# A change to a kernel

A Trainium2 kernel in Tile for eight cores. Each change is traced through the code before it is run; then its result is given, and at the end why.

## The inputs

From the reference program:

~~~python
kernel_name = 'mk_adaln_d1_jaxref_r4_345ef3'
~~~

The reference program's inputs, by name, type and shape, before any split over the cores:

~~~text
L0_attn_x: bfloat16 [16, 512, 256]
L0_attn_w_qkv: bfloat16 [256, 768]
L0_attn_w_proj: bfloat16 [256, 256]
L0_attn_b_proj: bfloat16 [256]
L0_ffn_router_weight: bfloat16 [16, 256]
L0_ffn_router_bias: bfloat16 [16]
L0_ffn_w_gate: bfloat16 [16, 128, 256]
L0_ffn_w_up: bfloat16 [16, 128, 256]
L0_ffn_w_down: bfloat16 [16, 256, 128]
L0_c: bfloat16 [16, 256]
L0_wmod: bfloat16 [256, 1536]
~~~

## The kernel

This version passes the check below.

~~~python
from contextlib import ExitStack
import numpy as np
import concourse.tile as tile
from concourse import mybir
F32 = mybir.dt.float32
BF = mybir.dt.bfloat16
ALU = mybir.AluOpType
AF = mybir.ActivationFunctionType
SHARD = ("core_a", "core_b", "hbm")
GROUPS = [list(range(8))]
NB, S, D, H, E = 2, 512, 256, 16, 16
def input_shard_spec():
    return {
        "L0_attn_x": (SHARD, None, None),
        "L0_c": (SHARD, None),
        "L0_ffn_w_gate": (SHARD, None, None),
        "L0_ffn_w_up": (SHARD, None, None),
        "L0_ffn_w_down": (SHARD, None, None),
    }
def _trig():
    inv = (1.0 / np.float32(10000.0) ** (np.arange(0, 16, 2, dtype=np.float32) / np.float32(16))).astype(np.float32)
    ang = (np.arange(S, dtype=np.float32)[None, :] * inv[:, None]).astype(np.float32)
    c, s = np.cos(ang), np.sin(ang)
    return np.tile(np.concatenate([c, c, s, s], 0), (4, 1)).astype(np.float32)
def _fold():
    r = np.arange(128)
    return ((r[:, None] // 32 == r[None, :] // 32) & (r[:, None] % 16 == r[None, :] % 16)).astype(np.float32)
CHUNKS = [(0, 0), (0, 1), (1, 0), (1, 1)]
def kernel(tc, ins, outs):
    nc = tc.nc
    V, G, A, T = nc.vector, nc.gpsimd, nc.scalar, nc.tensor
    x_in, c_in = ins["L0_attn_x"], ins["L0_c"]
    out = outs[0]
    out_v = out[:, :, :].rearrange("(r b) (c t p) f -> b c t r (p f)", b=2, c=2, t=2, p=128)
    npbf = mybir.dt.np(BF)
    trig_d = nc.inline_tensor(_trig(), name="trig_tab")
    fold_d = nc.inline_tensor(_fold().astype(npbf), name="fold_tab")
    id_d = nc.inline_tensor(np.eye(128, dtype=np.float32), name="ident_tab")
    idb_d = nc.inline_tensor(np.eye(128).astype(npbf), name="identb_tab")
    with ExitStack() as ctx:
        cst = ctx.enter_context(tc.tile_pool(name="cst", bufs=1))
        wrk = ctx.enter_context(tc.tile_pool(name="wrk", bufs=2))
        ppool = ctx.enter_context(tc.tile_pool(name="ppool", bufs=12))
        mw = ctx.enter_context(tc.tile_pool(name="mw", bufs=2))
        dram = ctx.enter_context(tc.tile_pool(name="dram", bufs=1, space=tile.bass.MemoryType.DRAM))
        ps = ctx.enter_context(tc.psum_pool(name="ps", bufs=1))
        xt = [cst.tile([128, 4, D], BF, name=f"xt{b}") for b in range(NB)]
        ct = cst.tile([128, 2, 2], BF, name="ct")
        idf = cst.tile([128, 128], F32, name="idf")
        wmod = cst.tile([128, 2, 1536], BF, name="wmod")
        wqkv = cst.tile([128, 2, 768], BF, name="wqkv")
        trig = cst.tile([128, S], F32, name="trig")
        fold = cst.tile([128, 128], BF, name="fold")
        wmod_v = ins["L0_wmod"][:, :].rearrange("(k p) n -> p k n", p=128)
        wqkv_v = ins["L0_attn_w_qkv"][:, :].rearrange("(k p) n -> p k n", p=128)
        x0_v = x_in[0].rearrange("(t p) f -> p t f", p=128)
        for b in range(NB):
            A.dma_start(out=ct[:, :, b], in_=c_in[b].rearrange("(k p) -> p k", p=128))
        for t2 in range(2):
            nc.sync.dma_start(out=xt[0][:, 2 * t2:2 * t2 + 2], in_=x0_v[:, 2 * t2:2 * t2 + 2])
        A.dma_start(out=wmod[:, :, 0:512], in_=wmod_v[:, :, 0:512])
        nc.sync.dma_start(out=wqkv[:, :, 0:512], in_=wqkv_v[:, :, 0:512])
        idb = cst.tile([128, 128], BF, name="idb")
        nc.sync.dma_start(out=idb[:], in_=idb_d[:, :])
        A.dma_start(out=trig[:], in_=trig_d[:, :])
        nc.sync.dma_start(out=fold[:], in_=fold_d[:, :])
        nc.sync.dma_start(out=idf[:], in_=id_d[:, :])
        nc.sync.dma_start(out=xt[1][:], in_=x_in[1].rearrange("(t p) f -> p t f", p=128))
        nc.sync.dma_start(out=wmod[:, :, 512:1536], in_=wmod_v[:, :, 512:1536])
        nc.sync.dma_start(out=wqkv[:, :, 512:768], in_=wqkv_v[:, :, 512:768])
        wg = cst.tile([128, 2, D], BF, name="wg")
        nc.sync.dma_start(out=wg[:], in_=ins["L0_ffn_w_gate"][:, :, :].rearrange("e i h -> i e h"))
        wu = cst.tile([128, 2, D], BF, name="wu")
        nc.sync.dma_start(out=wu[:], in_=ins["L0_ffn_w_up"][:, :, :].rearrange("e i h -> i e h"))
        wd = cst.tile([128, 2, 2, 128], BF, name="wd")
        for j in range(2):
            nc.sync.dma_start(out=wd[:, j], in_=ins["L0_ffn_w_down"][j].rearrange("(k p) i -> p k i", p=128))
        wproj = cst.tile([128, 2, D], BF, name="wproj")
        nc.sync.dma_start(out=wproj[:], in_=ins["L0_attn_w_proj"][:, :].rearrange("(k p) n -> p k n", p=128))
        bproj = cst.tile([128, D], BF, name="bproj")
        nc.sync.dma_start(out=bproj[:], in_=ins["L0_attn_b_proj"][:].partition_broadcast(128))
        rw = cst.tile([16, D], BF, name="rw")
        nc.sync.dma_start(out=rw[:], in_=ins["L0_ffn_router_weight"][:, :])
        rbias = cst.tile([128, E], BF, name="rbias")
        nc.sync.dma_start(out=rbias[:], in_=ins["L0_ffn_router_bias"][:].partition_broadcast(128))
        wmine = cst.tile([128, 2, 6, 128], BF, name="wmine")
        wall = cst.tile([128, 8, 2, 6, 128], BF, name="wall")
        wall_f = wall[:].rearrange("p r j q i -> p r (j q i)")
        ev = {bc: [dram.tile([8, 128, D], BF, name=f"ev{bc[0]}{bc[1]}{t}") for t in range(2)] for bc in CHUNKS}
        cc = ctx.enter_context(tc.collective(replica_groups=GROUPS, sems=9,
                                             shared_outs=[wall_f] + [t[:] for bc in CHUNKS for t in ev[bc]]))
        wz = cst.tile([128, 512], BF, name="wz")
        V.memset(wz[:], 0.0)
        wps = ps.tile([128, 512], F32, tag="b7", name="wps")
        for i in range(20):
            T.matmul(wps[:], lhsT=wz[:, 0:128], rhs=wz[:], start=True, stop=True)
        mhalf = cst.tile([128, 4], F32, name="mhalf")
        G.memset(mhalf[:], -0.5)
        onesf = cst.tile([128, 128], F32, name="onesf")
        G.memset(onesf[:], 1.0)
        s64 = cst.tile([128, 128], BF, name="s64")
        G.memset(s64[:], 1.0 / 64)
        modT = cst.tile([128, 12, 2], F32, name="modT")
        def layernorm_stats(src4, n, nm):
            st = wrk.tile([128, n, 6], F32, tag=f"st{n}", name=f"st_{nm}")
            mv = wrk.tile([128, n, 2], F32, tag=f"mv{n}", name=f"mv_{nm}")
            rs = wrk.tile([128, n], F32, tag=f"rs{n}", name=f"rs_{nm}")
            for t in range(n):
                V.bn_stats(st[:, t], src4[:, t])
                V.bn_aggr(mv[:, t], st[:, t])
            V.tensor_scalar(rs[:], mv[:, :, 1], 1e-5, None, ALU.add)
            G.tensor_tensor(rs[:], rs[:], mhalf[:, :n], ALU.pow)
            return mv, rs
        parts = cst.tile([128, 2, 3, 2], BF, name="parts")
        def silu_parts():
            th = cst.tile([128, 4], F32, name="th")
            sc = cst.tile([128, 2, 2], F32, name="sc")
            r1 = cst.tile([128, 2, 2], F32, name="r1")
            ctf = ct[:, :, :].rearrange("p k b -> p (k b)")
            A.activation(th[:], ctf, AF.Tanh, scale=0.5)
            rot = rotated_weights()
            next(rot)
            V.tensor_scalar(th[:], th[:], 0.5, 0.5, ALU.mult, ALU.add)
            next(rot)
            V.tensor_mul(sc[:].rearrange("p k b -> p (k b)"), th[:], ctf)
            next(rot)
            V.tensor_copy(parts[:, :, 0], sc[:])
            next(rot)
            V.tensor_sub(r1[:], sc[:], parts[:, :, 0])
            next(rot)
            V.tensor_copy(parts[:, :, 1], r1[:])
            next(rot)
            V.tensor_sub(parts[:, :, 2], r1[:], parts[:, :, 1])
        def modulation(kinds):
            k0, n = kinds[0], len(kinds)
            mps = ps.tile([128, 2 * n, 3, 2], F32, tag="b4", name=f"mps{k0}")
            for i in range(2 * n):
                col = k0 * 256 + i * 128
                for k in range(2):
                    T.matmul(mps[:, i].rearrange("p a b -> p (a b)"), lhsT=wmod[:, k, col:col + 128],
                             rhs=parts[:, k].rearrange("p a b -> p (a b)"), start=k == 0, stop=k == 1)
            V.tensor_reduce(modT[:, 2 * k0:2 * k0 + 2 * n], mps[:].rearrange("p i a b -> p i b a"),
                            mybir.AxisListType.X, ALU.add)
            for i in (1, 4):
                if i in kinds:
                    V.tensor_scalar(modT[:, 2 * i:2 * i + 2], modT[:, 2 * i:2 * i + 2], 1.0, None, ALU.add)
            for i in (2, 5):
                if i in kinds:
                    g = modT[:, 2 * i:2 * i + 2]
                    mag, sgn = (wrk.tile([128, 2, 2], F32, tag=f"{n}", name=f"{n}{i}") for n in ("mag", "sgn"))
                    V.tensor_scalar(sgn[:], g, 0.0, 0.5, ALU.is_ge, ALU.subtract)
                    V.scalar_tensor_tensor(mag[:], g, -1.0, g, ALU.mult, ALU.max)
                    V.tensor_scalar(mag[:], mag[:], 0.25, 2.0, ALU.max, ALU.mult)
                    V.tensor_mul(g, mag[:], sgn[:])
        wqk = cst.tile([128, 2, 32, 32], BF, name="wqk")
        wv4 = wqkv[:, :, 0:512].rearrange("p k (h d) -> p k h d", d=16)
        hT, QT, KT, VV = [], [], [], []
        etag, enum = [0], ["b4", "b5", "b6", "b7"]
        def etile(shape, dt, name):
            etag[0] = (etag[0] + 1) % len(enum)
            return ps.tile(shape, dt, tag=enum[etag[0]], name=name)
        def rotated_weights():
            for k in range(2):
                yield V.tensor_copy(wqk[:, k, :, 0:16], wv4[:, k])
                yield V.tensor_scalar(wqk[:, k, :, 16:24], wv4[:, k, :, 8:16], -1.0, None, ALU.mult)
                yield V.tensor_copy(wqk[:, k, :, 24:32], wv4[:, k, :, 0:8])
        def normed(b, mv, rs):
            hn = wrk.tile([128, 4, D], BF, tag="hn", name=f"hn{b}", bufs=1)
            for t in range(4):
                V.tensor_scalar(hn[:, t], xt[b][:, t], mv[:, t, 0:1], rs[:, t:t + 1], ALU.subtract, ALU.mult)
            return hn
        def project_h(b, hn):
            ht = cst.tile([128, 2, S], BF, name=f"hT{b}")
            for f in range(2):
                pt = etile([128, 4, 128], BF, f"pt{b}{f}")
                for t in range(4):
                    T.transpose(pt[:, t], hn[:, t, f * 128:(f + 1) * 128], idb[:])
                dst = ht[:, f].rearrange("p (t q) -> p t q", t=4)
                if f == 0:
                    A.activation(dst, pt[:], AF.Identity, scale=modT[:, 2 + f, b:b + 1], bias=modT[:, f, b:b + 1])
                else:
                    V.tensor_scalar(dst, pt[:], modT[:, 2 + f, b:b + 1], modT[:, f, b:b + 1], ALU.mult, ALU.add)
            hT.append(ht)
            QT.append(cst.tile([128, 4, S], BF, name=f"QT{b}"))
            KT.append(cst.tile([128, 4, S], BF, name=f"KT{b}"))
        def project_qk(b, g):
            ht = hT[b]
            for qk in range(2):
                p1 = etile([128, S], F32, f"pq{b}{g}{qk}")
                hh = qk * 16 + g * 4
                for k in range(2):
                    T.matmul(p1[:], lhsT=wqk[:, k, hh:hh + 4, :].rearrange("p h d -> p (h d)"),
                             rhs=ht[:, k], start=k == 0, stop=k == 1)
                if qk == 1:
                    V.tensor_mul(KT[b][:, g], p1[:], trig[:])
                else:
                    aq = wrk.tile([128, S], BF, tag="aq", name=f"aq{b}{g}")
                    V.tensor_mul(aq[:], p1[:], trig[:])
                    p2 = etile([128, S], F32, f"pf{b}{g}")
                    T.matmul(p2[:], lhsT=fold[:], rhs=aq[:], start=True, stop=True)
                    A.copy(QT[b][:, g], p2[:])
        def project_v(b):
            ht = hT[b]
            vt = cst.tile([128, 4, H, 17], BF, name=f"V{b}")
            G.memset(vt[:, :, :, 16:17], 1.0)
            for t2 in range(2):
                p1 = etile([128, 2, D], F32, f"pv{b}{t2}")
                for t in range(2):
                    q0 = (t2 * 2 + t) * 128
                    for k in range(2):
                        T.matmul(p1[:, t], lhsT=ht[:, k, q0:q0 + 128], rhs=wqkv[:, k, 512:768],
                                 start=k == 0, stop=k == 1)
                A.copy(vt[:, t2 * 2:t2 * 2 + 2, :, 0:16], p1[:].rearrange("p t (h d) -> p t h d", d=16))
            VV.append(vt)
        gaw, gbb, bgs = [], [], []
        x1 = [cst.tile([128, 4, D], F32, name=f"x1_{b}") for b in range(NB)]
        def gates(b):
            gp = etile([128, 2, D], F32, f"gp{b}")
            for i, kind in enumerate((2, 5)):
                for f in range(2):
                    dg = wrk.tile([128, 128], F32, tag="dg", name=f"dg{b}{i}{f}")
                    V.tensor_scalar(dg[:], idf[:], modT[:, 2 * kind + f, b:b + 1], None, ALU.mult)
                    T.matmul(gp[:, i, f * 128:(f + 1) * 128], lhsT=onesf[:], rhs=dg[:], start=True, stop=True)
            g2 = cst.tile([128, 2, D], F32, name=f"gate{b}")
            A.copy(g2[:], gp[:])
            wp = cst.tile([128, 2, D], BF, name=f"wp{b}")
            for k in range(2):
                V.tensor_mul(wp[:, k], wproj[:, k], g2[:, 0])
            bg = wrk.tile([128, D], F32, tag="bg", name=f"bg{b}")
            V.tensor_mul(bg[:], bproj[:], g2[:, 0])
            bgc = cst.tile([128, D], BF, name=f"bgc{b}")
            G.tensor_copy(bgc[:], bg[:])
            G.tensor_sub(bg[64:128], bg[64:128], bgc[64:128])
            G.tensor_copy(bgc[64:128], bg[64:128])
            bgs.append(bgc)
            gaw.append(wp)
            gbb.append(g2)
        def weights():
            for j in range(2):
                for part in range(2):
                    p1 = etile([128, 3, 128], BF, f"pw{j}{part}")
                    for n in range(3):
                        q = part * 3 + n
                        src = (wg[:, j, (q % 2) * 128:(q % 2 + 1) * 128] if q < 2 else
                               wu[:, j, (q % 2) * 128:(q % 2 + 1) * 128] if q < 4 else wd[:, j, q % 2])
                        T.transpose(p1[:, n], src, idb[:])
                    V.tensor_copy(wmine[:, j, part * 3:part * 3 + 3], p1[:])
            inc = cc.remote_dma_broadcast_einops(wall_f, wmine[:].rearrange("p j q i -> p (j q i)"),
                                                 remote_sem=cc.sems[0], repeat="R p f -> S p R f")
            cc.wait_inc(cc.sems[0], inc, acquire=[wall_f])
        rwT = cst.tile([128, 2, E], F32, name="rwT")
        rbias_f = cst.tile([128, E], F32, name="rbias_f")
        gs8 = cst.tile([128, 2, 8], F32, name="gs8")
        G.memset(gs8[:], -1e30)
        def router_weights():
            p1 = etile([128, 2, E], BF, "prw")
            for f in range(2):
                T.transpose(p1[:, f], rw[:, f * 128:(f + 1) * 128], idb[0:16, 0:16])
            V.tensor_copy(rwT[:], p1[:])
            V.tensor_copy(rbias_f[:], rbias[:])
        h2b, cbc, P, where = {}, {}, {}, {}
        recs = cst.tile([128, 8, H], F32, name="recs")
        def bursts_of(c):
            if c == 0:
                return [[(0, 0, 256, 0), (1, 128, 128, 256)]]
            return [[(0, 256, 256, 0), (1, 256, 256, 256)], [(2, 256, 256, 0), (3, 384, 128, 256)]]
        for c in range(2):
            for n, bu in enumerate(bursts_of(c)):
                for kt, q0, nq, off in bu:
                    where[c, kt] = (n, q0, off)
        def scores(b, c, g):
            for n, bu in enumerate(bursts_of(c)):
                used = bu[-1][3] + bu[-1][2]
                s = pS.tile([128, 4, 512], F32, tag="s", name=f"s{b}{c}{g}{n}")
                for kt, q0, nq, off in bu:
                    for i in range(4):
                        T.matmul(s[:, i, off:off + nq], lhsT=KT[b][32 * i:32 * i + 32, g, kt * 128:(kt + 1) * 128],
                                 rhs=QT[b][32 * i:32 * i + 32, g, q0:q0 + nq], start=True, stop=True)
                p = ppool.tile([128, 4, 512], BF, tag="P", name=f"P{b}{c}{g}{n}")
                A.activation(p[:, :, :used], s[:, :, :used], AF.Exp, scale=0.25)
                for kt, q0, nq, off in bu:
                    if kt >= 2 * c:
                        d = off + kt * 128 - q0
                        G.affine_select(p[:, :, d:d + 128], p[:, :, d:d + 128], [[0, 4], [1, 128]],
                                        ALU.is_ge, 0.0, base=0, channel_multiplier=-1)
                P[b, c, g, n] = p
        def chain(b, c):
            hf = wrk.tile([128, 2, 256], F32, tag="h2f", name=f"h2f{b}{c}")
            hb = wrk.tile([128, 2, 256], BF, tag="h2b", name=f"h2b{b}{c}", bufs=4)
            sg = wrk.tile([128, 2, E], F32, tag="r_sg", name=f"r_sg{b}{c}")
            for tt in range(2):
                qt = 2 * c + tt
                mt = f"b{4 + tt}"
                pv = ps.tile([128, H, 17], F32, tag=mt, name=f"pv{b}{qt}")
                for h in range(H):
                    g, i = divmod(h, 4)
                    for kt in range(qt + 1):
                        n, q0, off = where[c, kt]
                        d = off + qt * 128 - q0
                        T.matmul(pv[:, h], lhsT=P[b, c, g, n][:, i, d:d + 128], rhs=VV[b][:, kt, h],
                                 start=kt == 0, stop=kt == qt)
                rec = recs[:, 4 * b + qt]
                V.reciprocal(rec, pv[:, :, 16])
                o = wrk.tile([128, H, 16], BF, tag="o", name=f"o{b}{qt}")
                V.tensor_mul(o[:], pv[:, :, 0:16], rec.unsqueeze(2).to_broadcast([128, H, 16]))
                ot_ps = ps.tile([128, 2, 128], BF, tag=mt, name=f"otp{b}{qt}")
                of = o[:].rearrange("p h d -> p (h d)")
                for f in range(2):
                    T.transpose(ot_ps[:, f], of[:, f * 128:(f + 1) * 128], idb[:])
                ot = wrk.tile([128, 2, 128], BF, tag="ot", name=f"ot{b}{qt}")
                A.copy(ot[:], ot_ps[:])
                pj = ps.tile([128, 1, D], F32, tag=mt, name=f"pj{b}{qt}")
                T.matmul(pj[:, 0], lhsT=idb[:], rhs=xt[b][:, qt], start=True, stop=False)
                T.matmul(pj[:, 0], lhsT=s64[:], rhs=bgs[b][:], start=False, stop=False)
                for f in range(2):
                    T.matmul(pj[:, 0], lhsT=ot[:, f], rhs=gaw[b][:, f], start=False, stop=f == 1)
                mv, rs = layernorm_stats(pj, 1, f"f{b}{qt}")
                A.copy(x1[b][:, qt], pj[:, 0])
                h2n = wrk.tile([128, D], F32, tag="h2n", name=f"h2n{b}{qt}")
                V.tensor_scalar(h2n[:], pj[:, 0], mv[:, 0, 0:1], rs[:, 0:1], ALU.subtract, ALU.mult)
                hp = ps.tile([128, 2, 128], F32, tag=mt, name=f"hp{b}{qt}")
                for f in range(2):
                    T.transpose(hp[:, f], h2n[:, f * 128:(f + 1) * 128], idf[:])
                for f in range(2):
                    A.activation(hf[:, f, tt * 128:(tt + 1) * 128], hp[:, f], AF.Identity,
                                 scale=modT[:, 8 + f, b:b + 1], bias=modT[:, 6 + f, b:b + 1])
                lp = ps.tile([128, E], F32, tag=mt, name=f"lp{b}{qt}")
                for f in range(2):
                    T.matmul(lp[:], lhsT=hf[:, f, tt * 128:(tt + 1) * 128], rhs=rwT[:, f], start=f == 0, stop=f == 1)
                A.activation(sg[:, tt], lp[:], AF.Exp, scale=-1.0)
                G.tensor_copy(hb[:, :, tt * 128:(tt + 1) * 128], hf[:, :, tt * 128:(tt + 1) * 128])
            h2b[b, c] = hb
            def small(shape, nm, dt=F32):
                return wrk.tile(shape, dt, tag=f"r_{nm}", name=f"r_{nm}{b}{c}")
            V.tensor_scalar(sg[:], sg[:], 1.0, None, ALU.add)
            V.reciprocal(sg[:], sg[:])
            ss = small([128, 8, 4], "ss")
            V.tensor_add(ss[:].rearrange("p (t g) d -> p t (g d)", t=2), sg[:],
                         rbias_f[:].unsqueeze(1).to_broadcast([128, 2, E]))
            mx, s3 = small([128, 8, 2], "mx"), small([128, 8, 3], "s3")
            V.tensor_tensor(mx[:], ss[:, :, 0:2], ss[:, :, 2:4], ALU.max)
            V.tensor_add(s3[:, :, 0:2], ss[:, :, 0:2], ss[:, :, 2:4])
            V.tensor_add(s3[:, :, 2:3], mx[:, :, 0:1], mx[:, :, 1:2])
            V.tensor_reduce(gs8[:, :, 0:4], s3[:].rearrange("p (t g) d -> p t g d", t=2), mybir.AxisListType.X, ALU.max)
            g8, t8 = small([128, 2, 8], "g8"), small([128, 2, 8], "t8")
            pen, mk = small([128, 2, 4], "pen"), small([128, 2, E], "mk")
            wr, wsum = small([128, 2, E], "wr"), small([128, 2], "ws")
            for tt in range(2):
                V.max(g8[:, tt], gs8[:, tt])
            for tt in range(2):
                V.tensor_scalar(pen[:, tt], gs8[:, tt, 0:4], g8[:, tt, 1:2], -1e9, ALU.is_lt, ALU.mult)
            V.tensor_add(mk[:].rearrange("p t (g d) -> p (t g) d", d=4), ss[:],
                         pen[:].rearrange("p t g -> p (t g)").unsqueeze(2).to_broadcast([128, 8, 4]))
            for tt in range(2):
                V.max(t8[:, tt], mk[:, tt])
            for tt in range(2):
                V.scalar_tensor_tensor(wr[:, tt], mk[:, tt], t8[:, tt, 3:4], sg[:, tt], ALU.is_ge, ALU.mult,
                                       accum_out=wsum[:, tt:tt + 1])
            V.tensor_scalar(wsum[:], wsum[:], 1e-20, None, ALU.add)
            V.reciprocal(wsum[:], wsum[:])
            wb = small([128, 2, E], "wb", BF)
            for tt in range(2):
                V.tensor_scalar(wb[:, tt], wr[:, tt], wsum[:, tt:tt + 1], 1.25, ALU.mult, ALU.mult)
            cd = dram.tile([16, 256], BF, name=f"cd{b}{c}")
            for tt in range(2):
                nc.sync.dma_start(out=cd[:, tt * 128:(tt + 1) * 128].rearrange("e p -> p e"), in_=wb[:, tt])
            cb = mw.tile([128, E, 256], BF, tag="cb", name=f"cb{b}{c}", bufs=2)
            nc.sync.dma_start(out=cb[:].rearrange("p e q -> p (e q)"),
                              in_=cd[:].rearrange("e q -> (e q)").partition_broadcast(128))
            cbc[b, c] = cb
        def moe(b, c, slots, acc_tag):
            hb, cb = h2b[b, c], cbc[b, c]
            acc = ps.tile([128, 2, D], F32, tag=acc_tag, name=f"acc{b}{c}")
            e = 0
            while e < E:
                slot = slots(e)
                n, gp, up = slot
                for q, dst in enumerate((gp, up)):
                    for j in range(n):
                        for k in range(2):
                            T.matmul(dst[:, j * 256:(j + 1) * 256], lhsT=wall[:, (e + j) // 2, (e + j) % 2, q * 2 + k],
                                     rhs=hb[:, k], start=k == 0, stop=k == 1)
                w = n * 256
                tn = mw.tile([128, 512], F32, tag="tn", name=f"tn{b}{c}{e}")
                A.activation(tn[:, :w], gp, AF.Tanh, scale=0.5)
                a1 = mw.tile([128, 512], F32, tag="a1", name=f"a1{b}{c}{e}")
                V.scalar_tensor_tensor(a1[:, :w], tn[:, :w], 1.0, gp, ALU.add, ALU.mult)
                a2 = mw.tile([128, 512], BF, tag="a2", name=f"a2{b}{c}{e}", bufs=3)
                V.tensor_mul(a2[:, :w], a1[:, :w], up)
                a3 = mw.tile([128, 512], BF, tag="a3", name=f"a3{b}{c}{e}", bufs=3)
                G.tensor_mul(a3[:, :w], a2[:, :w], cb[:, e:e + n].rearrange("p e q -> p (e q)"))
                for j in range(n):
                    for tt in range(2):
                        T.matmul(acc[:, tt], lhsT=a3[:, j * 256 + tt * 128:j * 256 + (tt + 1) * 128],
                                 rhs=wall[:, (e + j) // 2, (e + j) % 2, 4:6].rearrange("p a i -> p (a i)"),
                                 start=(e == 0 and j == 0 and tt == 0), stop=(e + j == E - 1), skip_group_check=True)
                e += n
            yt = wrk.tile([128, 2, D], F32, tag="yt", name=f"yt{b}{c}", bufs=1)
            V.tensor_mul(yt[:], acc[:], gbb[b][:, 1:2].to_broadcast([128, 2, D]))
            mo = wrk.tile([128, 2, D], BF, tag="mo", name=f"mo{b}{c}", bufs=4)
            V.tensor_add(mo[:], yt[:], x1[b][:, 2 * c:2 * c + 2])
            for tt in range(2):
                e, sem = ev[b, c][tt], cc.sems[1 + 2 * CHUNKS.index((b, c)) + tt]
                inc = cc.remote_dma_broadcast_einops(e[:], mo[:, tt], remote_sem=sem, repeat="R p f -> S R p f")
                cc.wait_inc(sem, inc, acquire=[e[:]])
                nc.sync.dma_start(out=out_v[b, c, tt], in_=e[:].rearrange("r p f -> r (p f)"))
        def one_bank(e):
            t = ps.tile([128, 512], F32, tag="b6", name=f"gu{nc.get_next_instruction_name()}")
            return 1, t[:, 0:256], t[:, 256:512]
        with tc.manual_schedule(engines={mybir.EngineType.DVE}):
            st0 = layernorm_stats(xt[0], 4, "a0")
            silu_parts()
            hn0 = normed(0, *st0)
            modulation([0, 1])
            project_h(0, hn0)
            st1 = layernorm_stats(xt[1], 4, "a1")
        psS = ExitStack()
        pS = psS.enter_context(tc.psum_pool(name="pS", bufs=1))
        for g in range(4):
            project_qk(0, g)
            scores(0, 0, g)
        project_v(0)
        modulation([2, 3, 4, 5])
        gates(0)
        weights()
        router_weights()
        enum[:] = ["b6", "b7"]
        project_h(1, normed(1, *st1))
        for g in range(4):
            project_qk(1, g)
            scores(0, 1, g)
            if g == 1:
                chain(0, 0)
        project_v(1)
        gates(1)
        for g in range(4):
            scores(1, 0, g)
        chain(0, 1)
        for g in range(4):
            scores(1, 1, g)
        chain(1, 0)
        chain(1, 1)
        psS.close()
        pW = ctx.enter_context(tc.psum_pool(name="pW", bufs=1, reuse_waits="tile"))
        turn = [0]
        def two_banks(late):
            def slots(e):
                turn[0] = (turn[0] + 1) % (3 if late else 2)
                pool, a = ((ps, 4), (pW, 0), (pW, 2))[turn[0] if late else 1 + turn[0]]
                g, u = (pool.tile([128, 512], F32, tag=f"{'b' if pool is ps else 'w'}{a + i}",
                                  name=f"gu{i}{nc.get_next_instruction_name()}") for i in range(2))
                return 2, g[:], u[:]
            return slots
        moe(0, 0, lambda e: one_bank(e) if e < 8 else two_banks(False)(e), "b7")
        moe(0, 1, two_banks(False), "b6")
        moe(1, 0, two_banks(True), "b7")
        moe(1, 1, two_banks(True), "b6")
~~~

## The check

Each version is built for the chip and then run in the instruction-level simulator with its race detector on. The run must end, and the outputs must be finite and agree with the reference within bounds. A version can fail by a data race, a semaphore race, a deadlock, NaN or inf, wrong values, a read of memory that it has not written, or a refusal by the build. The simulator fills memory that was never written with NaN and refuses most reads of bytes that still belong to an earlier tile. Tile gives a tile its slot at its first write; tiles of one tag take their slots in the order in which the code first writes them, while other ready work may be reordered; a deadlock over slots is found when the kernel is built. The race detector takes semaphore waits and drains, with what follows from them, as order. Queue order serves between TensorE's matmuls and transposes, except in the row-tile case below; on another engine it does not order a compute instruction's write after an earlier compute instruction's read, whatever the distance. It also counts as data races, when nothing orders them, two engines on one PSUM bank and 32-partition quadrant, reads included; two matmuls from different row tiles of one tiling mode into one bank and quadrant; and two Pool instructions in which different Q7 cores both read or both write the same 16 partitions, the cores being counted from each operand's start partition. A wait on an engine's compute instruction covers its earlier compute instructions. Most reads of SBUF or PSUM bytes last written under another tensor's name are refused, padding included.

## Change 1, to the kernel above

~~~diff
--- before.py
+++ after.py
@@ -31,7 +31,7 @@
     V, G, A, T = nc.vector, nc.gpsimd, nc.scalar, nc.tensor
     x_in, c_in = ins["L0_attn_x"], ins["L0_c"]
     out = outs[0]
-    out_v = out[:, :, :].rearrange("(r b) (c t p) f -> b c t r (p f)", b=2, c=2, t=2, p=128)
+    out_v = out[:, :, :].rearrange("(r b) (c t p) f -> b c t p r f", b=2, c=2, t=2, p=128)
     npbf = mybir.dt.np(BF)
     trig_d = nc.inline_tensor(_trig(), name="trig_tab")
     fold_d = nc.inline_tensor(_fold().astype(npbf), name="fold_tab")
@@ -40,7 +40,7 @@
     with ExitStack() as ctx:
         cst = ctx.enter_context(tc.tile_pool(name="cst", bufs=1))
         wrk = ctx.enter_context(tc.tile_pool(name="wrk", bufs=2))
-        ppool = ctx.enter_context(tc.tile_pool(name="ppool", bufs=12))
+        ppool = ctx.enter_context(tc.tile_pool(name="ppool", bufs=15))
         mw = ctx.enter_context(tc.tile_pool(name="mw", bufs=2))
         dram = ctx.enter_context(tc.tile_pool(name="dram", bufs=1, space=tile.bass.MemoryType.DRAM))
         ps = ctx.enter_context(tc.psum_pool(name="ps", bufs=1))
@@ -86,12 +86,13 @@
         wmine = cst.tile([128, 2, 6, 128], BF, name="wmine")
         wall = cst.tile([128, 8, 2, 6, 128], BF, name="wall")
         wall_f = wall[:].rearrange("p r j q i -> p r (j q i)")
-        ev = {bc: [dram.tile([8, 128, D], BF, name=f"ev{bc[0]}{bc[1]}{t}") for t in range(2)] for bc in CHUNKS}
+        ev = {(b, c): [cst.tile([128, 8, D], BF, name=f"ev{b}{c}{t}") if b == 1 else
+                       dram.tile([8, 128, D], BF, name=f"ev{b}{c}{t}") for t in range(2)] for b, c in CHUNKS}
         cc = ctx.enter_context(tc.collective(replica_groups=GROUPS, sems=9,
                                              shared_outs=[wall_f] + [t[:] for bc in CHUNKS for t in ev[bc]]))
         wz = cst.tile([128, 512], BF, name="wz")
         V.memset(wz[:], 0.0)
-        wps = ps.tile([128, 512], F32, tag="b7", name="wps")
+        wps = ps.tile([128, 512], F32, tag="acc", name="wps")
         for i in range(20):
             T.matmul(wps[:], lhsT=wz[:, 0:128], rhs=wz[:], start=True, stop=True)
         mhalf = cst.tile([128, 4], F32, name="mhalf")
@@ -133,7 +134,7 @@
             V.tensor_sub(parts[:, :, 2], r1[:], parts[:, :, 1])
         def modulation(kinds):
             k0, n = kinds[0], len(kinds)
-            mps = ps.tile([128, 2 * n, 3, 2], F32, tag="b4", name=f"mps{k0}")
+            mps = ps.tile([128, 2 * n, 3, 2], F32, tag="x", name=f"mps{k0}", bufs=3)
             for i in range(2 * n):
                 col = k0 * 256 + i * 128
                 for k in range(2):
@@ -155,10 +156,8 @@
         wqk = cst.tile([128, 2, 32, 32], BF, name="wqk")
         wv4 = wqkv[:, :, 0:512].rearrange("p k (h d) -> p k h d", d=16)
         hT, QT, KT, VV = [], [], [], []
-        etag, enum = [0], ["b4", "b5", "b6", "b7"]
         def etile(shape, dt, name):
-            etag[0] = (etag[0] + 1) % len(enum)
-            return ps.tile(shape, dt, tag=enum[etag[0]], name=name)
+            return ps.tile(shape, dt, tag="x", name=name, bufs=3)
         def rotated_weights():
             for k in range(2):
                 yield V.tensor_copy(wqk[:, k, :, 0:16], wv4[:, k])
@@ -258,7 +257,7 @@
                 T.transpose(p1[:, f], rw[:, f * 128:(f + 1) * 128], idb[0:16, 0:16])
             V.tensor_copy(rwT[:], p1[:])
             V.tensor_copy(rbias_f[:], rbias[:])
-        h2b, cbc, P, where = {}, {}, {}, {}
+        h2b, cbc, cb_dma, P, where = {}, {}, {}, {}, {}
         recs = cst.tile([128, 8, H], F32, name="recs")
         def bursts_of(c):
             if c == 0:
@@ -268,32 +267,35 @@
             for n, bu in enumerate(bursts_of(c)):
                 for kt, q0, nq, off in bu:
                     where[c, kt] = (n, q0, off)
+        sturn = [0]
         def scores(b, c, g):
-            for n, bu in enumerate(bursts_of(c)):
-                used = bu[-1][3] + bu[-1][2]
-                s = pS.tile([128, 4, 512], F32, tag="s", name=f"s{b}{c}{g}{n}")
-                for kt, q0, nq, off in bu:
-                    for i in range(4):
-                        T.matmul(s[:, i, off:off + nq], lhsT=KT[b][32 * i:32 * i + 32, g, kt * 128:(kt + 1) * 128],
-                                 rhs=QT[b][32 * i:32 * i + 32, g, q0:q0 + nq], start=True, stop=True)
-                p = ppool.tile([128, 4, 512], BF, tag="P", name=f"P{b}{c}{g}{n}")
-                A.activation(p[:, :, :used], s[:, :, :used], AF.Exp, scale=0.25)
-                for kt, q0, nq, off in bu:
-                    if kt >= 2 * c:
-                        d = off + kt * 128 - q0
-                        G.affine_select(p[:, :, d:d + 128], p[:, :, d:d + 128], [[0, 4], [1, 128]],
-                                        ALU.is_ge, 0.0, base=0, channel_multiplier=-1)
-                P[b, c, g, n] = p
+            for hp in range(2):
+                for n, bu in enumerate(bursts_of(c)):
+                    used = bu[-1][3] + bu[-1][2]
+                    sturn[0] ^= 1
+                    s = pS.tile([128, 2, 512], F32, tag=f"s{sturn[0]}", name=f"s{b}{c}{g}{hp}{n}")
+                    for kt, q0, nq, off in bu:
+                        for i in range(2):
+                            r = 64 * hp + 32 * i
+                            T.matmul(s[:, i, off:off + nq], lhsT=KT[b][r:r + 32, g, kt * 128:(kt + 1) * 128],
+                                     rhs=QT[b][r:r + 32, g, q0:q0 + nq], start=True, stop=True)
+                    p = ppool.tile([128, 2, 512], BF, tag="P", name=f"P{b}{c}{g}{hp}{n}")
+                    A.activation(p[:, :, :used], s[:, :, :used], AF.Exp, scale=0.25)
+                    for kt, q0, nq, off in bu:
+                        if kt >= 2 * c:
+                            d = off + kt * 128 - q0
+                            G.affine_select(p[:, :, d:d + 128], p[:, :, d:d + 128], [[0, 2], [1, 128]],
+                                            ALU.is_ge, 0.0, base=0, channel_multiplier=-1)
+                    P[b, c, 2 * g + hp, n] = p
         def chain(b, c):
             hf = wrk.tile([128, 2, 256], F32, tag="h2f", name=f"h2f{b}{c}")
             hb = wrk.tile([128, 2, 256], BF, tag="h2b", name=f"h2b{b}{c}", bufs=4)
             sg = wrk.tile([128, 2, E], F32, tag="r_sg", name=f"r_sg{b}{c}")
             for tt in range(2):
                 qt = 2 * c + tt
-                mt = f"b{4 + tt}"
-                pv = ps.tile([128, H, 17], F32, tag=mt, name=f"pv{b}{qt}")
+                pv = ps.tile([128, H, 17], F32, tag="x", bufs=3, name=f"pv{b}{qt}")
                 for h in range(H):
-                    g, i = divmod(h, 4)
+                    g, i = divmod(h, 2)
                     for kt in range(qt + 1):
                         n, q0, off = where[c, kt]
                         d = off + qt * 128 - q0
@@ -303,13 +305,13 @@
                 V.reciprocal(rec, pv[:, :, 16])
                 o = wrk.tile([128, H, 16], BF, tag="o", name=f"o{b}{qt}")
                 V.tensor_mul(o[:], pv[:, :, 0:16], rec.unsqueeze(2).to_broadcast([128, H, 16]))
-                ot_ps = ps.tile([128, 2, 128], BF, tag=mt, name=f"otp{b}{qt}")
+                ot_ps = ps.tile([128, 2, 128], BF, tag="x", bufs=3, name=f"otp{b}{qt}")
                 of = o[:].rearrange("p h d -> p (h d)")
                 for f in range(2):
                     T.transpose(ot_ps[:, f], of[:, f * 128:(f + 1) * 128], idb[:])
                 ot = wrk.tile([128, 2, 128], BF, tag="ot", name=f"ot{b}{qt}")
-                A.copy(ot[:], ot_ps[:])
-                pj = ps.tile([128, 1, D], F32, tag=mt, name=f"pj{b}{qt}")
+                V.tensor_copy(ot[:], ot_ps[:])
+                pj = ps.tile([128, 1, D], F32, tag="x", bufs=3, name=f"pj{b}{qt}")
                 T.matmul(pj[:, 0], lhsT=idb[:], rhs=xt[b][:, qt], start=True, stop=False)
                 T.matmul(pj[:, 0], lhsT=s64[:], rhs=bgs[b][:], start=False, stop=False)
                 for f in range(2):
@@ -318,13 +320,13 @@
                 A.copy(x1[b][:, qt], pj[:, 0])
                 h2n = wrk.tile([128, D], F32, tag="h2n", name=f"h2n{b}{qt}")
                 V.tensor_scalar(h2n[:], pj[:, 0], mv[:, 0, 0:1], rs[:, 0:1], ALU.subtract, ALU.mult)
-                hp = ps.tile([128, 2, 128], F32, tag=mt, name=f"hp{b}{qt}")
+                hp = ps.tile([128, 2, 128], F32, tag="x", bufs=3, name=f"hp{b}{qt}")
                 for f in range(2):
                     T.transpose(hp[:, f], h2n[:, f * 128:(f + 1) * 128], idf[:])
                 for f in range(2):
                     A.activation(hf[:, f, tt * 128:(tt + 1) * 128], hp[:, f], AF.Identity,
                                  scale=modT[:, 8 + f, b:b + 1], bias=modT[:, 6 + f, b:b + 1])
-                lp = ps.tile([128, E], F32, tag=mt, name=f"lp{b}{qt}")
+                lp = ps.tile([128, E], F32, tag="x", bufs=3, name=f"lp{b}{qt}")
                 for f in range(2):
                     T.matmul(lp[:], lhsT=hf[:, f, tt * 128:(tt + 1) * 128], rhs=rwT[:, f], start=f == 0, stop=f == 1)
                 A.activation(sg[:, tt], lp[:], AF.Exp, scale=-1.0)
@@ -364,49 +366,56 @@
             cd = dram.tile([16, 256], BF, name=f"cd{b}{c}")
             for tt in range(2):
                 nc.sync.dma_start(out=cd[:, tt * 128:(tt + 1) * 128].rearrange("e p -> p e"), in_=wb[:, tt])
-            cb = mw.tile([128, E, 256], BF, tag="cb", name=f"cb{b}{c}", bufs=2)
-            nc.sync.dma_start(out=cb[:].rearrange("p e q -> p (e q)"),
+            cb = mw.tile([128, E, 256], BF, tag="cb", name=f"cb{b}{c}", bufs=3)
+            cb_dma[b, c] = nc.sync.dma_start(out=cb[:].rearrange("p e q -> p (e q)"),
                               in_=cd[:].rearrange("e q -> (e q)").partition_broadcast(128))
             cbc[b, c] = cb
-        def moe(b, c, slots, acc_tag):
+        def moe(b, c, tiles, slots, acc_tag="acc"):
             hb, cb = h2b[b, c], cbc[b, c]
-            acc = ps.tile([128, 2, D], F32, tag=acc_tag, name=f"acc{b}{c}")
+            q0, w = tiles[0] * 128, len(tiles) * 128
+            nm = f"{b}{c}{tiles[0]}"
+            acc = ps.tile([128, len(tiles), D], F32, tag=acc_tag, bufs=3 if acc_tag == "x" else 1, name=f"acc{nm}")
             e = 0
             while e < E:
-                slot = slots(e)
-                n, gp, up = slot
+                n, gp, up = slots(w)
                 for q, dst in enumerate((gp, up)):
                     for j in range(n):
                         for k in range(2):
-                            T.matmul(dst[:, j * 256:(j + 1) * 256], lhsT=wall[:, (e + j) // 2, (e + j) % 2, q * 2 + k],
-                                     rhs=hb[:, k], start=k == 0, stop=k == 1)
-                w = n * 256
-                tn = mw.tile([128, 512], F32, tag="tn", name=f"tn{b}{c}{e}")
-                A.activation(tn[:, :w], gp, AF.Tanh, scale=0.5)
-                a1 = mw.tile([128, 512], F32, tag="a1", name=f"a1{b}{c}{e}")
-                V.scalar_tensor_tensor(a1[:, :w], tn[:, :w], 1.0, gp, ALU.add, ALU.mult)
-                a2 = mw.tile([128, 512], BF, tag="a2", name=f"a2{b}{c}{e}", bufs=3)
-                V.tensor_mul(a2[:, :w], a1[:, :w], up)
-                a3 = mw.tile([128, 512], BF, tag="a3", name=f"a3{b}{c}{e}", bufs=3)
-                G.tensor_mul(a3[:, :w], a2[:, :w], cb[:, e:e + n].rearrange("p e q -> p (e q)"))
+                            mm = T.matmul(dst[:, j * w:(j + 1) * w], lhsT=wall[:, (e + j) // 2, (e + j) % 2, q * 2 + k],
+                                          rhs=hb[:, k, q0:q0 + w], start=k == 0, stop=k == 1)
+                            if q + j + k == 0:
+                                tc.add_manual_dep(mm.ins, cb_dma[b, c].ins.name, mybir.DependencyInfo(
+                                    mybir.DependencyClass.Sync, mybir.DependencyReason.DATA), reason="routing weights")
+                m = n * w
+                tn = mw.tile([128, 512], F32, tag="tn", name=f"tn{nm}{e}")
+                A.activation(tn[:, :m], gp, AF.Tanh, scale=0.5)
+                a1 = mw.tile([128, 512], F32, tag="a1", name=f"a1{nm}{e}")
+                V.scalar_tensor_tensor(a1[:, :m], tn[:, :m], 1.0, gp, ALU.add, ALU.mult)
+                a2 = mw.tile([128, 512], BF, tag="a2", name=f"a2{nm}{e}", bufs=3)
+                V.tensor_mul(a2[:, :m], a1[:, :m], up)
+                a3 = mw.tile([128, 512], BF, tag="a3", name=f"a3{nm}{e}", bufs=3)
+                eng = V if last_piece == (b, c, tiles[-1]) and e + 2 * n >= E else G
+                eng.tensor_mul(a3[:, :m].rearrange("p (e q) -> p e q", q=w), a2[:, :m].rearrange("p (e q) -> p e q", q=w),
+                               cb[:, e:e + n, q0:q0 + w])
                 for j in range(n):
-                    for tt in range(2):
-                        T.matmul(acc[:, tt], lhsT=a3[:, j * 256 + tt * 128:j * 256 + (tt + 1) * 128],
+                    for i in range(len(tiles)):
+                        T.matmul(acc[:, i], lhsT=a3[:, j * w + i * 128:j * w + (i + 1) * 128],
                                  rhs=wall[:, (e + j) // 2, (e + j) % 2, 4:6].rearrange("p a i -> p (a i)"),
-                                 start=(e == 0 and j == 0 and tt == 0), stop=(e + j == E - 1), skip_group_check=True)
+                                 start=(e == 0 and j == 0 and i == 0), stop=(e + j == E - 1), skip_group_check=True)
                 e += n
-            yt = wrk.tile([128, 2, D], F32, tag="yt", name=f"yt{b}{c}", bufs=1)
-            V.tensor_mul(yt[:], acc[:], gbb[b][:, 1:2].to_broadcast([128, 2, D]))
-            mo = wrk.tile([128, 2, D], BF, tag="mo", name=f"mo{b}{c}", bufs=4)
-            V.tensor_add(mo[:], yt[:], x1[b][:, 2 * c:2 * c + 2])
-            for tt in range(2):
-                e, sem = ev[b, c][tt], cc.sems[1 + 2 * CHUNKS.index((b, c)) + tt]
-                inc = cc.remote_dma_broadcast_einops(e[:], mo[:, tt], remote_sem=sem, repeat="R p f -> S R p f")
-                cc.wait_inc(sem, inc, acquire=[e[:]])
-                nc.sync.dma_start(out=out_v[b, c, tt], in_=e[:].rearrange("r p f -> r (p f)"))
-        def one_bank(e):
-            t = ps.tile([128, 512], F32, tag="b6", name=f"gu{nc.get_next_instruction_name()}")
-            return 1, t[:, 0:256], t[:, 256:512]
+            nt = len(tiles)
+            yt = wrk.tile([128, nt, D], F32, tag=f"yt{nt}", name=f"yt{nm}", bufs=1)
+            V.tensor_mul(yt[:], acc[:], gbb[b][:, 1:2].to_broadcast([128, nt, D]))
+            mo = wrk.tile([128, nt, D], BF, tag=f"mo{nt}", name=f"mo{nm}", bufs=3 if nt == 2 else 2)
+            t0 = 2 * c + tiles[0]
+            V.tensor_add(mo[:], yt[:], x1[b][:, t0:t0 + nt])
+            for i, tt in enumerate(tiles):
+                d, sem = ev[b, c][tt], cc.sems[1 + 2 * CHUNKS.index((b, c)) + tt]
+                inc = cc.remote_dma_broadcast_einops(d[:], mo[:, i], remote_sem=sem,
+                                                     repeat="R p f -> S p R f" if b == 1 else "R p f -> S R p f")
+                cc.wait_inc(sem, inc, acquire=[d[:]])
+                nc.sync.dma_start(out=out_v[b, c, tt], in_=d[:] if b == 1 else d[:].rearrange("r p f -> p r f"))
+        last_piece = (1, 1, 1)
         with tc.manual_schedule(engines={mybir.EngineType.DVE}):
             st0 = layernorm_stats(xt[0], 4, "a0")
             silu_parts()
@@ -424,7 +433,6 @@
         gates(0)
         weights()
         router_weights()
-        enum[:] = ["b6", "b7"]
         project_h(1, normed(1, *st1))
         for g in range(4):
             project_qk(1, g)
@@ -442,16 +450,20 @@
         chain(1, 1)
         psS.close()
         pW = ctx.enter_context(tc.psum_pool(name="pW", bufs=1, reuse_waits="tile"))
-        turn = [0]
-        def two_banks(late):
-            def slots(e):
-                turn[0] = (turn[0] + 1) % (3 if late else 2)
-                pool, a = ((ps, 4), (pW, 0), (pW, 2))[turn[0] if late else 1 + turn[0]]
-                g, u = (pool.tile([128, 512], F32, tag=f"{'b' if pool is ps else 'w'}{a + i}",
-                                  name=f"gu{i}{nc.get_next_instruction_name()}") for i in range(2))
-                return 2, g[:], u[:]
-            return slots
-        moe(0, 0, lambda e: one_bank(e) if e < 8 else two_banks(False)(e), "b7")
-        moe(0, 1, two_banks(False), "b6")
-        moe(1, 0, two_banks(True), "b7")
-        moe(1, 1, two_banks(True), "b6")
+        turn, count = [0], [0]
+        def gu(w):
+            count[0] += 1
+            if count[0] <= 8:
+                t = ps.tile([128, 512], F32, tag="x", bufs=3, name=f"gu{count[0]}")
+                return 1, t[:, 0:w], t[:, w:2 * w]
+            turn[0] = (turn[0] + 1) % 3
+            if turn[0] == 2:
+                g, u = (ps.tile([128, 512], F32, tag="x", bufs=3, name=f"gu{count[0]}{i}") for i in range(2))
+            else:
+                g, u = (pW.tile([128, 512], F32, tag=f"w{2 * turn[0] + i}", name=f"gu{count[0]}{i}") for i in range(2))
+            return 512 // w, g[:], u[:]
+        moe(0, 0, [0, 1], gu)
+        moe(0, 1, [0, 1], gu)
+        moe(1, 0, [0, 1], gu)
+        moe(1, 1, [0], gu)
+        moe(1, 1, [1], gu)
~~~

### Trace

1. Hunks in order.
 - `out_v`: rearranged to `b c t p r f`.
 - `ppool`: bufs 12 to 15.
 - `ev`: for b=1 becomes an SBUF tile [128, 8, 256] BF.
 - `wps`: tag "b7" becomes "acc".
 - `mps` and `etile`: tags b4..b7 become tag "x", bufs=3.
 - `cb_dma`: new dict.
 - `scores`: split into `hp` halves, `s` is [128, 2, 512] on tags s0/s1, P is [128, 2, 512], key `2 * g + hp`.
 - `chain`: all PSUM tiles on "x", `divmod(h, 2)`, `ot` copied by VectorE.
 - `cb`: bufs 2 to 3, its DMA kept.
 - `moe`: takes `tiles`, new manual dependency, the last products on VectorE, new `yt`/`mo` tags, two broadcast layouts.
 - `enum[:]` line removed.
 - `gu` replaces `one_bank`/`two_banks`; `moe(1, 1)` runs in two pieces.

2. PSUM banks. Is the sum still eight? `ps` holds x (3) and acc (1), four banks. `pS` holds s0 and s1, each [2, 512] F32, 4 KiB, two banks: four more. After `psS.close()`, `pW` uses w0..w3, four banks. 4 + 4 = 8 in both phases. Largest x tile: [128, 2, 256] F32, 2048 bytes, one bank. Closed.

3. Row tiles in one bank? For hp=0, r = 0 and 32; for hp=1, r = 64 and 96. Within one `s`, index i owns its own 2 KiB bank and a single r. For c=0 there is one burst: first trip hp0 goes to s1, hp1 to s0. For c=1: hp0 n0 s1, n1 s0, hp1 n0 s1. So s1's bank 0 gets row tile 0, then row tile 64, but these are successive tiles of tag s1. The second takes the slot only after the release, which depends on `A.activation(p..., s...)`, which waits for the first matmuls. The Trainium skill's PSUM page forbids different row tiles in one bank at once; the slot wait separates them. Closed.

4. P indexing. Is each key that `chain` reads written? Head h gives g = h // 2 in 0..7, i = h % 2. `scores` stores `2 * g + hp`; its rows 64*hp + 32*i belong to head 4g + 2hp + i. For h = 7: g = 3, i = 1, stored by scores g=1, hp=1, r = 96; head 4+2+1 = 7. It agrees.

5. P slots. Old count: c=0 gave 4 tiles per (b, c), c=1 gave 8, out of 12 slots. Live before the old `chain(0, 1)`: 8 of (0,1) plus 4 of (1,0), exactly 12. New count: c=0 gives 4 g × 2 hp × 1 = 8; c=1 gives 4 × 2 × 2 = 16. Slots: 15.
 First trips: eight tiles of (0,0), then four of (0,1,g=0), then three of g=1 fill 15. The sixteenth needs a (0,0) tile freed. `chain(0, 0)` comes later in the code but depends only on the eight (0,0) tiles, `VV[0]` and earlier x tiles, so it can run and free eight. No stop there.

6. Can `chain(0, 1)` work with 15 slots? It has qt = 2 and qt = 3. For qt = 2, kt runs 0..2, and `where[1, kt]` gives n = 0, 0, 1, so both n are read for each g in 0..7: 16 tiles. For qt = 3, kt 0..3 gives n = 0, 0, 1, 1: the same 16 tiles. Every tile P[0, 1, g, n] therefore has readers in both `pv` tiles.
 The sixteenth, P[0,1,7,1], needs one of the fifteen other (0,1) tiles freed once the (0,0) tiles have been reused. A tile is released only after all its accessors, including the qt = 3 matmul.

7. Could the qt = 3 matmuls of early heads run before the qt = 2 heads finish, freeing P[0,1,0,0]? The `pv` of qt = 3 is a tag "x" tile. Code order of first writes in that tag: pv2, otp2, pj2, hp2, lp2, pv3. pv3's first write comes after otp2's, as a tag's tiles are first written in code order. otp2 is written by `T.transpose(ot_ps[:, f], of[...])`, which needs `o`, written by `V.tensor_mul(o[:], pv[:, :, 0:16], ...)` over all sixteen heads of pv2. Heads 14 and 15 read P[0,1,7,1] at kt = 2.
 The circle: P[0,1,7,1] waits for a slot; the slot waits for pv3's matmul; pv3 waits for otp2; otp2 waits for all of pv2; pv2 waits for P[0,1,7,1]. Three x slots do not help, since the order forbids pv3 from passing otp2. P's (0,1) tiles also precede those of (1,0) in the tag, so nothing else can free a slot. The circle exists on every schedule.

8. Does the build run out of SBUF first? Bytes per partition, padded to 32.
 - `cst`: 112704, of which wall 24576, QT/KT 16384, new ev 16384, x1 8192, wmod 6144, the rest 41024.
 - `ppool`: 15 × 2048 = 30720.
 - `mw`: tn 4096 + a1 4096 + a2 3072 + a3 3072 + cb 24576 = 38912.
 - `wrk`: about 29120 (h2f 4096, h2b 4096, mo 4096, yt 3072, and others).
 Sum 211456, against about 208 KiB usable by the Trainium skill's SBUF page. It fits by about 1,400 bytes; a sixteenth P slot would make 213504.

9. Remaining places. `ev` for b=1: the destination "S p R f" matches [128, 8, 256], and the store from `d[:]` has shape p r f like `out_v[b, c, tt]`; for b=0, `r p f -> p r f` matches too. Semaphores: nine, index 1 + 2*3 + 1 = 8 is the last; each is used once, so `moe(1, 1)` in two pieces repeats none.
 Fourth `cb` with three buffers: cb11 waits for `moe(0, 0)`, whose x tiles follow chain(1,1)'s x tiles, and those do not read cb. The manual dependency on `cb_dma[b, c]` points to an earlier DMA. No circle there.
 `gu` with w = 128: 512 // 128 = 4 experts, 4 × 128 = 512 columns, one bank; 16 / 4 is whole. The `count <= 8` case is used only with w = 256, where 2w = 512. The `a3` products on VectorE and GpSimd read SBUF only. All close.

10. Weighing. The layouts, banks, semaphores and bytes close. The one fault is that `chain(0, 1)` needs sixteen simultaneous P tiles and the pool holds fifteen, with the tag "x" order barring early release. It depends on no timing, so the build is expected to find a slot deadlock before anything is simulated.

Verdict before the run: it deadlocks (chance of passing: 4 in 100).

### Result

The version deadlocked.

~~~text
concourse.bass_interp.DeadlockException: Deadlock detected!
Tile P01311_841 (needed by I-842, InstActivation from kernel.py::283) is waiting for a slot of tag 'P' of pool 'ppool' (bufs=15); all of that tag's slots are held by P01000_532, P01001_539, P01010_548, P01011_555, P01100_576, P01101_583, P01110_592, P01111_599, P01200_774, P01201_781, P01210_790, P01211_797, P01300_818, P01301_825, P01310_834.
Tile s10010_892 (needed by I-893, InstMatmult from kernel.py::280) is waiting for a slot of tag 's0' of pool 'pS' (bufs=1); all of that tag's slots are held by s01311_836.
Tile s10100_901 (needed by I-902, InstMatmult from kernel.py::280) is waiting for a slot of tag 's1' of pool 'pS' (bufs=1); all of that tag's slots are held by s10000_883.
If the tiles on a line above must be live at the same time, raise bufs= for their tag or give some of them another tag.
Core 0, ins I-843, InstTensorScalarAffineSelect from kernel.py::287 deadlocked waiting for instruction I-842, InstActivation from kernel.py::283 to complete in instruction I-843
Core 0, ins I-844, InstTensorScalarAffineSelect from kernel.py::287 deadlocked waiting for instruction I-842, InstActivation from kernel.py::283 to complete in instruction I-844
Core 0, ins I-889, InstActivation from kernel.py::283 deadlocked waiting for instruction I-842, InstActivation from kernel.py::283 to start in instruction I-889
Core 0, ins I-894, InstMatmult from kernel.py::280 deadlocked waiting for instruction I-893, InstMatmult from kernel.py::280 to start in instruction I-894
Core 0, ins I-895, InstMatmult from kernel.py::280 deadlocked waiting for instruction I-894, InstMatmult from kernel.py::280 to start in instruction I-895
Core 0, ins I-895, InstMatmult from concourse/kern
~~~

## Trying a fix

Steps 6 and 7 found it. `P01311_841` is P[0,1,7,1]; the fifteen listed holders are the other (0,1) tiles. The `s0` and `s1` lines follow from it; the message is cut. The repair needs sixteen slots; a tag per `used` width gives them in fewer bytes.

~~~diff
--- before.py
+++ after.py
@@ -41,5 +41,5 @@
         cst = ctx.enter_context(tc.tile_pool(name="cst", bufs=1))
         wrk = ctx.enter_context(tc.tile_pool(name="wrk", bufs=2))
-        ppool = ctx.enter_context(tc.tile_pool(name="ppool", bufs=15))
+        ppool = ctx.enter_context(tc.tile_pool(name="ppool", bufs=8))
         mw = ctx.enter_context(tc.tile_pool(name="mw", bufs=2))
         dram = ctx.enter_context(tc.tile_pool(name="dram", bufs=1, space=tile.bass.MemoryType.DRAM))
@@ -280,5 +280,5 @@
                             T.matmul(s[:, i, off:off + nq], lhsT=KT[b][r:r + 32, g, kt * 128:(kt + 1) * 128],
                                      rhs=QT[b][r:r + 32, g, q0:q0 + nq], start=True, stop=True)
-                    p = ppool.tile([128, 2, 512], BF, tag="P", name=f"P{b}{c}{g}{hp}{n}")
+                    p = ppool.tile([128, 2, used], BF, tag=f"P{used}", name=f"P{b}{c}{g}{hp}{n}")
                     A.activation(p[:, :, :used], s[:, :, :used], AF.Exp, scale=0.25)
                     for kt, q0, nq, off in bu:
~~~

Eight 512-wide and eight 384-wide slots hold all sixteen (0,1) tiles, in 8 × 2048 + 8 × 1536 = 28672 bytes against 30720. The 384 tag waits in turn for `chain(0, 0)`, `chain(0, 1)` and `chain(1, 0)`; each needs only tiles already placed, and no earlier `x` tile reads a blocked one. All slices end by 384. The risk is a second fault in `moe` or the SBUF broadcasts, which the deadlock hid. Chance of passing: 80 in 100.

The patched version passed the check.

The run confirms that sixteen slots end the deadlock and that `moe` and the SBUF broadcasts, which it had hidden, pass with them; it was not on a chip, and tests neither the byte sums nor a hunk alone. The patch cures the fault for the check. "All slices end by 384" holds for the 384-wide tiles; in the 512-wide ones the slice of kt=1 for qt=3 ends at 512, within their width. The patch gives up placing (0,1) n=1 tiles before `chain(0, 0)` releases a slot. A ninth 384-wide buffer would make 30208 bytes, still under 30720.

## Why change 1 failed

The deciding rule, that tiles of one tag are first written in code order, is part of the check's text; a slot comes free only after the last accessor of its tile. Before the change, c=1 made eight four-head tiles per batch, so twelve slots also held four of (1,0).

On a chip. The build stops while the instructions are being ordered, so no program exists and nothing reaches a chip.

The trace in hindsight. The forecast was right, and for the right cause; steps 6 and 7 decided it.

Step 5 is false in one phrase: `chain(0, 0)` "depends only on the eight (0,0) tiles, `VV[0]` and earlier x tiles". It also reads `xt[0]`, `bgs[0]`, `gaw[0]`, `modT` and `rwT`, and qt=1's `pv` follows qt=0's `pj`, `hp` and `lp` in tag "x". All of those can be produced without the blocked tile, so the conclusion stands.

The step 8 sums recount to 211456 bytes; by the same sums the patched version comes to 209408. The code that steps 3, 4 and 9 close ran in the patched version and passed the check.

To carry over. When a change splits the tiles of a tag into more, smaller ones, recount how many a single consumer reads before its first release and compare that with `bufs`, including the order that other tags impose on the consumers.
